# A change to a kernel

A Trainium2 kernel in raw Bass. Each change is traced through the code before it is run; then its result is given, and at the end why.

## The inputs

From the reference program:

~~~python
kernel_name = 'mk_cond_seq_d4_seqx_r4_44f69a'
~~~

The reference program's inputs, by name, type and shape:

~~~text
x: float32 [16, 256, 256]
cond_1024: float32 [16, 256]
L0_cond_wq: float32 [256, 256]
L0_cond_wk: float32 [64, 256]
L0_cond_wv: float32 [64, 256]
L0_cond_wo: float32 [256, 256]
L0_cond_w1: float32 [1024, 256]
L0_cond_b1: float32 [1024]
L0_cond_w2: float32 [256, 1024]
L0_cond_b2: float32 [256]
L0_cond_wc: float32 [1536, 256]
L0_cond_bc: float32 [1536]
L1_cond_Wqkv: float32 [256, 768]
L1_cond_Wproj: float32 [256, 256]
L1_cond_bproj: float32 [256]
L1_cond_W1: float32 [256, 1024]
L1_cond_b1: float32 [1024]
L1_cond_W2: float32 [1024, 256]
L1_cond_b2: float32 [256]
L1_cond_g1: float32 [256]
L1_cond_be1: float32 [256]
L1_cond_g2: float32 [256]
L1_cond_be2: float32 [256]
L1_cond_Wada: float32 [256, 1536]
L1_cond_bada: float32 [1536]
L2_cond_Wqkv: float32 [256, 768]
L2_cond_bqkv: float32 [768]
L2_cond_Wproj: float32 [256, 256]
L2_cond_bproj: float32 [256]
L2_cond_W1: float32 [256, 1024]
L2_cond_b1: float32 [1024]
L2_cond_W2: float32 [1024, 256]
L2_cond_b2: float32 [256]
L2_cond_Wt: float32 [256, 1536]
L2_cond_bt: float32 [1536]
L2_cond_g1: float32 [256]
L2_cond_be1: float32 [256]
L2_cond_g2: float32 [256]
L2_cond_be2: float32 [256]
L3_cond_g1: float32 [256]
L3_cond_g2: float32 [256]
L3_cond_w_qkv: float32 [256, 768]
L3_cond_b_qkv: float32 [768]
L3_cond_w_ao: float32 [256, 256]
L3_cond_b_ao: float32 [256]
L3_cond_w_fc: float32 [256, 2048]
L3_cond_b_fc: float32 [2048]
L3_cond_w_fo: float32 [1024, 256]
L3_cond_b_fo: float32 [256]
L3_cond_w_t1: float32 [256, 512]
L3_cond_b_t1: float32 [512]
L3_cond_w_t2: float32 [256, 1024]
L3_cond_b_t2: float32 [1024]
~~~

## The kernel

This version passes the check below. Parts that the changes do not touch are left out, as marked.

~~~python
import numpy as np
import concourse.bass as bass
from concourse import mybir
from contextlib import ExitStack
F32 = mybir.dt.float32
F32R = mybir.dt.float32r
BF16 = mybir.dt.bfloat16
ALU = mybir.AluOpType
ACT = mybir.ActivationFunctionType
AX = mybir.AxisListType
P = 128
NL = 4
NSEQ = 16
T = 256
D = 256
H = 16
HD = D // H
DFF = 1024
NT = T // P
KD = D // P
NJ = DFF // P
HB = H // 2
STK = 48
ROWS = 64
RING = 4
STACKED = 16 * 4
SCRATCHED = 16 * 6
PRING = 8
NTILE = NL * NSEQ
SCALE = HD ** -0.5
MASKED = -1.0e30
EPS = (1e-5, 1e-5, 1e-5, float(np.finfo(np.float32).eps))
CAUSAL, ROPE = 1, 3
QKV_BIAS = (False, False, True, True)
WQ_COLS = (3 * D, 3 * D, 3 * D, 5 * D)
W1_COLS = (DFF, DFF, DFF, 2 * DFF)
V_SC1, V_SH1, V_SC2, V_SH2, V_G1, V_BE1, V_G2, V_BE2, V_BQ, V_BK, V_BV, V_BQR, V_BKR = range(0, 26, 2)
V_B1 = 26
V_T1 = 42
NVEC = 46
C_S1, C_B1, C_S2, C_B2 = 0, 2, 4, 6
H2T_AT = 8
CHUNK = 1024
def build(nc, a, out):
    ctx = ExitStack()
    with ctx:
        def sb(name, shape, dt=F32):
            return ctx.enter_context(nc.sbuf_tensor(name, shape, dt))
        def sem(name):
            return ctx.enter_context(nc.semaphore(name))
        X = sb("X", [P, NSEQ, NT, D])
        IDENT = sb("IDENT", [P, P])
        IDENTB = sb("IDENTB", [P, P], BF16)
        MASK = sb("MASK", [P, 2, 2, T], BF16)
        ROT = sb("ROT", [P, 2, T])
        VEC = sb("VEC", [P, NL, NVEC])
        COND = sb("COND", [P, NL, 8, NSEQ])
        HALF = sb("HALF", [P, NT])
        WQ = [[sb(f"WQ{p}{x}", [P, KD, max(WQ_COLS[p::2])], F32R) for x in "hl"] for p in range(2)]
        WO = [sb(f"WO{x}", [P, KD, D], F32R) for x in "hl"]
        RAW = [sb(f"RAW{i}", [P, CHUNK // 2]) for i in range(2)]
        XQ = sb("XQ", [P, NT, D])
        TOK = sb("TOK", [P, NT, D])
        ST1, ST2 = sb("ST1", [P, NT, 6]), sb("ST2", [P, NT, 6])
        MV1, MV2 = sb("MV1", [P, NT, 2]), sb("MV2", [P, NT, 2])
        RS1, RS2 = sb("RS1", [P, NT]), sb("RS2", [P, NT])
        TV = sb("TV", [P, NT])
        HF = sb("HF", [P, KD, T])
        H1 = [sb(f"H1{x}", [P, KD, T], F32R) for x in "hl"]
        H2 = [sb(f"H2{x}", [P, KD, T], F32R) for x in "hl"]
        QHL = sb("QHL", [P, 2, KD, T], F32R)
        KHL = sb("KHL", [P, 2, KD, T], F32R)
        QS = sb("QS", [P, HB, T], F32R)
        KS = sb("KS", [P, HB, T], F32R)
        V = sb("V", [P, NT, H, 32])
        NEGM = sb("NEGM", [P, NT, H])
        MT = sb("MT", [H, T], F32R)
        PR = sb("PR", [P, PRING, NT, T])
        OR = sb("OR", [P, 4, T])
        RZ = sb("RZ", [P, NT, H])
        G = sb("G", [P, RING, T])
        GH = [sb(f"GH{x}", [P, RING, T], F32R) for x in "hl"]
        GA = sb("GA", [P, 2, D])
        GM = sb("GM", [P, 2, D])
        B = ctx.enter_context(nc.psum_tensor("B", [P, 8, 512], F32))
        def bank(n, parts=2):
            return B[:, n, :].rearrange("p (a b) -> p a b", a=parts)
        sp_x, sp_const, sp_cw, sp_gs = sem("sp_x"), sem("sp_const"), sem("sp_cw"), sem("sp_gs")
        sp_raw = [sem("sp_raw0"), sem("sp_raw1")]
        sp_ga, sp_gm, sp_scr, sp_stk, sp_mt, sp_out = (sem("sp_" + x) for x in ("ga", "gm", "scr", "stk", "mt", "out"))
        pe_h1, pe_q, pe_k, pe_v, pe_s, pe_mt, pe_st, pe_pv, pe_ot1, pe_ot2, pe_wo, pe_h2, pe_up, pe_dn = (
            sem("pe_" + x) for x in ("h1", "q", "k", "v", "s", "mt", "st", "pv", "ot1", "ot2", "wo", "h2", "up", "dn"))
        ac_h1, ac_v, ac_mt, ac_exp, ac_o, ac_ot, ac_h2, ac_g, ac_w = (
            sem("ac_" + x) for x in ("h1", "v", "mt", "exp", "o", "ot", "h2", "g", "w"))
        dv_st1, dv_mv1, dv_xn1, dv_st2, dv_mv2, dv_xn2, dv_h1, dv_h2, dv_qh, dv_q, dv_kh, dv_k = (
            sem("dv_" + x) for x in ("st1", "mv1", "xn1", "st2", "mv2", "xn2", "h1", "h2", "qh", "q", "kh", "k"))
        dv_max, dv_rz, dv_on, dv_ot, dv_wo, dv_dn, dv_gh, dv_g, dv_rot, dv_rot2 = (
            sem("dv_" + x) for x in ("max", "rz", "on", "ot", "wo", "dn", "gh", "g", "rot", "rot2"))
        po_t1, po_rs1, po_t2, po_rs2, po_h1, po_h2, po_gl, po_xb1, po_x1, po_xb2, po_x2, po_w, po_init = (
            sem("po_" + x) for x in ("t1", "rs1", "t2", "rs2", "h1", "h2", "gl", "xb1", "x1", "xb2", "x2", "w", "init"))
        pc, cc, vc = sem("pe_cond"), sem("ac_cond"), sem("dv_cond")
        dv_init = sem("dv_init")
        q_scr = nc.dram_tensor("q_scratch", [3, HD, HB, KD, T], F32, kind="Internal").ap()
        k_scr = nc.dram_tensor("k_scratch", [3, HD, HB, KD, T], F32, kind="Internal").ap()
        g_scr = nc.dram_tensor("gate_scratch", [NL - 1, NSEQ, 4, D], F32, kind="Internal").ap()
        with ExitStack() as early:
            def esb(name, shape, dt=F32):
                return early.enter_context(nc.sbuf_tensor(name, shape, dt))
            CW = [esb(f"CW{l}", [P, KD, 6 * D]) for l in range(3)]
            CT1 = X[:, 8:10, :, :].rearrange("p s t d -> p s (t d)")
            CT2 = X[:, 10:14, :, :].rearrange("p (k s) t d -> p k (s t d)", k=KD)
            CT = esb("CT", [P, KD, NSEQ])
            SC = esb("SC", [P, KD, NSEQ])
            SLU = esb("SLU", [P, KD, NSEQ])
            Z3 = esb("Z3", [P, KD, NSEQ])
            U = esb("U", [P, 2, NSEQ])
            U2 = esb("U2", [P, 2, NSEQ])
            flat = PR[:].rearrange("p a b c -> p (a b c)")
            GR = flat[0:NSEQ, 0:12 * D].rearrange("p (l r d) -> p l r d", l=NL - 1, r=4)
            RB = [flat[0:NSEQ, 12 * D:16 * D].rearrange("p (r d) -> p r d", r=4), OR[0:NSEQ], G[0:NSEQ]]
# ... lines 121 to 125 left out
            def _(sp):
                sp.dma_start(CT[:], a["c_t"]).then_inc(sp_cw, 16)
                for l in range(3):
                    sp.dma_start(CW[l][:], a[f"cw{l}"].rearrange("(k p) n -> p k n", p=P)).then_inc(sp_cw, 16)
                sp.dma_start(CT1, a["cw_t1"].rearrange("(k p) n -> p k n", p=P)).then_inc(sp_cw, 16)
                sp.dma_start(CT2, a["cw_t2"].rearrange("(k p) n -> p k n", p=P)).then_inc(sp_cw, 16)
                sp.dma_start(VEC[:], a["vec"]).then_inc(sp_cw, 16)
                for l in range(3):
                    sp.dma_start(RB[l], a["rows"][l].partition_broadcast(NSEQ)).then_inc(sp_cw, 16)
                sp.dma_start(IDENT[:], a["ident"]).then_inc(sp_const, 16)
                sp.dma_start(ROT[:], a["rot"]).then_inc(sp_const, 16)
                sp.dma_start(MASK[:], a["mask"]).then_inc(sp_const, 16)
                sp.dma_start(IDENTB[:], a["ident_b"]).then_inc(sp_const, 16)
                x_in = a["x"].rearrange("s (t p) d -> p s t d", p=P)
                sp.dma_start(X[:, 0:8], x_in[:, 0:8]).then_inc(sp_x, 16)
                sp.wait_ge(vc, 10)
                sp.dma_start(g_scr.rearrange("l s r d -> s l r d"), GR).then_inc(sp_gs, 16)
                sp.wait_ge(pc, 5)
                sp.dma_start(X[:, 8:16], x_in[:, 8:16]).then_inc(sp_x, 16)
                sp.wait_ge(sp_gs, 16)
                sp.wait_ge(sp_x, 32)
                sp.wait_ge(sp_const, 64)
            @block.gpsimd
            def _(po):
                nc.gpsimd.memset(HALF[:], -0.5).then_inc(po_init, 1)
                nc.gpsimd.memset(QS[:].bitcast(F32), 0.0).then_inc(po_init, 1)
                nc.gpsimd.memset(KS[:].bitcast(F32), 1.0).then_inc(po_init, 1)
                nc.gpsimd.memset(V[:], 0.0).then_inc(po_init, 1)
                po.wait_ge(po_init, 4)
                nc.gpsimd.memset(V[:, :, :, HD:HD + 1], 1.0).then_inc(po_init, 1)
                po.wait_ge(po_init, 5)
            @block.scalar
            def _(ac):
                ac.wait_ge(sp_cw, 10 * 16)
                nc.scalar.activation(SC[:], CT[:], ACT.Silu).then_inc(cc, 1)
                ac.wait_ge(pc, 1)
                for k in range(KD):
                    nc.scalar.activation(SLU[:, k, :], t1tile[:, KD + k, :], ACT.Silu,
                                         bias=VEC[:, ROPE, V_T1 + KD + k:V_T1 + KD + k + 1]).then_inc(cc, 1)
            @block.tensor
            def _(pe):
                pe.wait_ge(sp_cw, 10 * 16)
                for f in range(2 * KD):
                    for k in range(KD):
                        last = nc.tensor.matmul(t1tile[:, f, :], CT1[:, k, f * P:(f + 1) * P], CT[:, k, :],
                                                start=(k == 0), stop=(k == KD - 1))
                last.then_inc(pc, 1)
                pe.wait_ge(cc, 1)
                for l in range(3):
                    for r, c0 in enumerate((2 * D, 5 * D)):
                        for k in range(KD):
                            last = nc.tensor.matmul(bank(2 + l)[0:NSEQ, r, :], SC[:, k, :], CW[l][:, k, c0:c0 + D],
                                                    start=(k == 0), stop=(k == KD - 1))
                    last.then_inc(pc, 1)
                for l in range(NL):
                    if l == ROPE:
                        pe.wait_ge(vc, 4)
                    w, m = (CT2, Z3) if l == ROPE else (CW[l], SC)
                    for c, c0 in enumerate(starts[l]):
                        for f in range(KD):
                            for k in range(KD):
                                last = nc.tensor.matmul(ctile[:, 8 * l + 2 * c + f, :],
                                                        w[:, k, c0 + f * P:c0 + (f + 1) * P], m[:, k, :],
                                                        start=(k == 0), stop=(k == KD - 1))
                last.then_inc(pc, 1)
            @block.vector
            def _(dv):
                n = [0]
                def chain(ins):
                    n[0] += 1
                    ins.then_inc(dv_init, 1)
                def settle():
                    dv.wait_ge(dv_init, n[0])
                dv.wait_ge(sp_cw, 10 * 16)
                dv.wait_ge(cc, 3)
                for k in range(KD):
                    nc.vector.scalar_tensor_tensor(Z3[:, k, :], t1tile[:, k, :], VEC[:, ROPE, V_T1 + k:V_T1 + k + 1],
                                                   SLU[:, k, :], ALU.add, ALU.mult).then_inc(vc, 2)
                for l in range(3):
                    dv.wait_ge(pc, 2 + l)
                    for r in range(2):
                        chain(nc.vector.tensor_tensor(GR[:, l, 2 * r, :], bank(2 + l)[0:NSEQ, r, :],
                                                      RB[l][:, 2 * r, :], ALU.add))
                settle()
                for l in range(3):
                    for r in range(2):
                        nc.vector.tensor_tensor(GR[:, l, 2 * r + 1, :], GR[:, l, 2 * r, :], RB[l][:, 2 * r + 1, :],
                                                ALU.mult).then_inc(vc, 1)
                dv.wait_ge(pc, 5)
                for l in range(NL):
                    for half, (sc, sh, g, be, cs, cb) in enumerate(((V_SC1, V_SH1, V_G1, V_BE1, C_S1, C_B1),
                                                                   (V_SC2, V_SH2, V_G2, V_BE2, C_S2, C_B2))):
                        for f in range(KD):
                            def vec(c):
                                return VEC[:, l, c + f:c + f + 1]
                            tile = 8 * l + 4 * half + f
                            chain(nc.vector.tensor_scalar(U[:, f, :], ctile[:, tile, :], vec(sc), 1.0, ALU.add, ALU.add))
                            chain(nc.vector.tensor_scalar(U2[:, f, :], ctile[:, tile + KD, :], vec(sh), None, ALU.add))
                            settle()
                            chain(nc.vector.tensor_scalar(COND[:, l, cs + f, :], U[:, f, :], vec(g), None, ALU.mult))
                            chain(nc.vector.scalar_tensor_tensor(COND[:, l, cb + f, :], U[:, f, :], vec(be), U2[:, f, :],
                                                                 ALU.mult, ALU.add))
                            settle()
        W1 = [sb(f"W1{x}", [P, KD, 2 * DFF], F32R) for x in "hl"]
        W2 = [sb(f"W2{x}", [P, NJ, D], F32R) for x in "hl"]
        HC = CHUNK // 2
# ... lines 232 to 287 left out
        def seq(s):
            return slice(s, s + 1) if isinstance(s, int) else bass.ds(s, 1)
        def at_least(eng, s, value):
            if not isinstance(value, int) or value > 0:
                eng.wait_ge(s, value)
        def apart(eng):
            eng.nop(nofuse=True)
        def steps(eng, body):
            t = -2
            for l in range(NL):
                lo = NSEQ * l + 2 + (l in (0, ROPE))
                hi = NSEQ * l + NSEQ - 2
                while t < lo:
                    body(Step(t, None))
                    t += 1
                with eng.Fori(lo, hi) as i:
                    body(Step(i, l))
                t = hi
            while t < NTILE + 2:
                body(Step(t, None))
                t += 1
        block = ctx.enter_context(nc.Block())
        @block.tensor
        def _(pe):
# ... lines 312 to 315 left out
            def project(dst, w, x):
                for k in range(KD):
                    last = product(dst, [v[:, k] for v in w], [v[:, k] for v in x], k == 0, k == KD - 1)
                return last
            def cols(w, c):
                return [v[:, :, c:c + P] for v in w]
            def weights(l, what):
                pe.wait_ge(ac_w, done[l, what])
                pe.wait_ge(po_w, done[l, what])
            def body(s):
                def scores(h):
                    a_, b = s.a, ROWS * (h // HB)
                    if h == 0:
                        pe.wait_ge(sp_stk, STACKED * (a_ + 1))
                        at_least(pe, ac_exp, H * s.na)
                    elif h >= 2:
                        pe.wait_ge(dv_max, H * a_ + h - 1)
                    for i in range(NT):
                        dst = bank(4 + h % 2)[:, i, :]
                        last = nc.tensor.matmul(dst, QS[b:b + STK, h % HB, i * P:(i + 1) * P], KS[b:b + STK, h % HB, :],
                                                start=True, stop=(s.la != CAUSAL))
                        if s.la == CAUSAL:
                            last = nc.tensor.matmul(dst, IDENTB[:], MASK[:, 0, i, :], start=False, stop=True)
                    last.then_inc(pe_s, 1)
                def up(j):
                    m, dst = s.m, bank(3 - j % 2)
                    if j == 0:
                        weights(s.lm, "1")
                        pe.wait_ge(dv_h2, m + 1)
                        pe.wait_ge(po_h2, m + 1)
                        at_least(pe, dv_k, s.nq)
                    elif j == 1:
                        at_least(pe, dv_k, s.nq)
                        at_least(pe, ac_v, s.nq)
                    elif s.lm == ROPE:
                        pe.wait_ge(dv_g, NJ * (m - NSEQ * ROPE) + j - 1)
                    else:
                        pe.wait_ge(ac_g, NJ * m + j - 1)
                    last = project(dst[:, 0, :], cols(W1, j * P), H2)
                    if s.lm == ROPE:
                        last = project(dst[:, 1, :], cols(W1, DFF + j * P), H2)
                    last.then_inc(pe_up, 1)
                def down(j):
                    m = s.m
                    if j == 0:
                        weights(s.lm, "2")
                        at_least(pe, dv_wo, s.r_done)
                        at_least(pe, ac_o, 2 * s.na)
                    pe.wait_ge(dv_gh, NJ * m + j + 1)
                    pe.wait_ge(po_gl, NJ * m + j + 1)
                    for i in range(NT):
                        for n, (x, y) in enumerate(((0, 0), (0, 1), (1, 0))):
                            last = nc.tensor.matmul(bank(7)[:, i, :], GH[x][:, j % RING, i * P:(i + 1) * P],
                                                    W2[y][:, j, :], start=(j == 0 and n == 0 and i == 0),
                                                    stop=(j == NJ - 1 and n == 2), skip_group_check=True)
                    last.then_inc(pe_dn, 1)
                def to_features(dst, src):
                    for f in range(KD):
                        for i in range(NT):
                            last = nc.tensor.transpose(dst[:, f, i * P:(i + 1) * P], src[:, i, f * P:(f + 1) * P], IDENT[:])
                    return last
                def outputs_to_tokens():
                    pe.wait_ge(ac_o, 2 * s.r + 2)
                    at_least(pe, ac_h2, s.nr)
                    at_least(pe, dv_q, s.nq)
                    for i in range(NT):
                        for g in range(4):
                            last = nc.tensor.transpose(bank(i, 4)[:, g, :], OR[:, g, i * P:(i + 1) * P], IDENT[:])
                        last.then_inc(pe_ot1, 1)
                def outputs_to_features():
                    pe.wait_ge(dv_on, 2 * s.r + 2)
                    to_features(bank(6), TOK).then_inc(pe_ot2, 1)
                def output_projection():
                    weights(s.lr, "o")
                    pe.wait_ge(ac_ot, s.r + 1)
                    pe.wait_ge(dv_ot, s.r + 1)
                    for i in range(NT):
                        for k in range(KD):
                            last = product(bank(7)[:, i, :], [x[:, k, i * P:(i + 1) * P] for x in H1],
                                           [w[:, k, :] for w in WO], k == 0, k == KD - 1)
                    last.then_inc(pe_wo, 1)
                def norm_1():
                    pe.wait_ge(dv_xn1, s.q + 1)
                    at_least(pe, dv_q, s.nq)
                    at_least(pe, dv_on, 2 * s.r_done)
                    to_features(bank(1), XQ).then_inc(pe_h1, 1)
                def norm_2():
                    pe.wait_ge(dv_xn2, s.r + 1)
                    to_features(bank(0), TOK).then_inc(pe_h2, 1)
                for j in range(NJ):
                    if s.r is not None:
                        if j == 1:
                            outputs_to_tokens()
                        if j == 3:
                            outputs_to_features()
                        if j == 5:
                            output_projection()
                    if j == 6 and s.q is not None:
                        norm_1()
                    if s.m is not None:
                        up(j)
                        if j >= 6:
                            down(j - 6)
                for h in range(H):
                    if s.a is not None:
                        scores(h)
                    if h % 2 == 1 and h // 2 + 2 < NJ and s.m is not None:
                        down(h // 2 + 2)
                    if h == H2T_AT and s.r is not None:
                        norm_2()
                if s.q is not None:
                    wq, rope = WQ[s.lq % 2], s.lq == ROPE
                    weights(s.lq, "q")
                    pe.wait_ge(dv_h1, s.q + 1)
                    pe.wait_ge(po_h1, s.q + 1)
                    for f in range(KD):
                        last = project(bank(1)[:, f, :], cols(wq, f * P), H1)
                    if rope:
                        at_least(pe, ac_h2, s.r_done)
                        for f in range(KD):
                            last = project(bank(0)[:, f, :], cols(wq, 3 * D + f * P), H1)
                    last.then_inc(pe_q, 1)
                if s.a is not None:
                    pe.wait_ge(dv_max, H * s.a + H)
                    at_least(pe, ac_ot, s.r_done)
                    at_least(pe, dv_ot, s.r_done)
                    for i in range(NT):
                        last = nc.tensor.transpose(B[0:H, 6, i * P:(i + 1) * P], NEGM[:, i, :], IDENT[:])
                    last.then_inc(pe_mt, 1)
                if s.q is not None:
                    if s.m is not None:
                        if s.lm == ROPE:
                            pe.wait_ge(dv_g, NJ * (s.m - NSEQ * ROPE) + NJ)
                        else:
                            pe.wait_ge(ac_g, NJ * s.m + NJ)
                    at_least(pe, ac_v, s.nq)
                    at_least(pe, dv_k, s.nq)
                    for f in range(KD):
                        last = project(bank(3)[:, f, :], cols(wq, D + f * P), H1)
                    if rope:
                        for f in range(KD):
                            last = project(bank(2)[:, f, :], cols(wq, 4 * D + f * P), H1)
                    last.then_inc(pe_k, 1)
                def values():
                    if rope:
                        pe.wait_ge(dv_k, s.q + 1)
                    for i in range(NT):
                        for k in range(KD):
                            last = product(bank(2)[:, i, :], [x[:, k, i * P:(i + 1) * P] for x in H1],
                                           [w[:, k, 2 * D:3 * D] for w in wq], k == 0, k == KD - 1)
                    last.then_inc(pe_v, 1)
                if s.q is not None and (s.a is None or not rope):
                    values()
                if s.a is not None:
                    a_ = s.a
                    def outputs(g):
                        pe.wait_ge(ac_exp, H * a_ + 4 * g + 4)
                        if g == 0:
                            pe.wait_ge(ac_v, a_ + 1)
                            pe.wait_ge(ac_mt, a_ + 1)
                        if g == 2:
                            at_least(pe, dv_dn, s.m_done)
                        for k in range(NT):
                            for j in range(4):
                                h = 4 * g + j
                                last = nc.tensor.matmul(bank(6 + g // 2)[32 * j:32 * j + 32, g % 2, :],
                                                        V[:, k, h, :], PR[:, h % PRING, k, :],
                                                        start=(k == 0), stop=(k == NT - 1))
                        last.then_inc(pe_pv, 1)
                    pe.wait_ge(sp_mt, 32 * (a_ + 1))
                    for h in range(H):
                        b = ROWS * (h // HB)
                        if h >= 2:
                            pe.wait_ge(ac_exp, H * a_ + h - 1)
                        for k in range(NT):
                            dst = bank(4 + h % 2)[:, k, :]
                            last = nc.tensor.matmul(dst, KS[b:b + ROWS, h % HB, k * P:(k + 1) * P],
                                                    QS[b:b + ROWS, h % HB, :], start=True, stop=(s.la != CAUSAL))
                            if s.la == CAUSAL:
                                last = nc.tensor.matmul(dst, IDENTB[:], MASK[:, 1, k, :], start=False, stop=True)
                        last.then_inc(pe_st, 1)
                        if h % 4 == 2 and h > 4:
                            outputs(h // 4 - 1)
                        if h == HB and s.q is not None and rope:
                            values()
                    outputs(3)
            steps(pe, body)
        @block.scalar
        def _(ac):
            def split_hi(l, what):
                for n in range(first[l, what], done[l, what]):
                    ac.wait_ge(sp_raw[n % 2], 16 * (n // 2 + 1))
                    nc.scalar.activation(order[n][1][0], raw_view(n), ACT.Copy).then_inc(ac_w, 1)
            def cond(s, layer, sequence, c):
                return COND[:, layer, c, seq(sequence)]
            def body(s):
                if s.m is None:
                    if s.r is not None:
                        outputs_hi(s)
                    modulate(s, s.q, s.lq, s.sq, 0)
                for j in range(NJ) if s.m is not None else ():
                    m = s.m
                    ac.wait_ge(pe_up, NJ * m + j + 1)
                    if j == 0:
                        at_least(ac, dv_k, s.nq)
                    at_least(ac, dv_gh, NJ * m + j + 1 - RING)
                    at_least(ac, po_gl, NJ * m + j + 1 - RING)
                    if s.lm == ROPE:
                        nc.scalar.activation(G[:, j % RING, :], bank(3 - j % 2)[:, 1, :], ACT.Silu,
                                             bias=VEC[:, ROPE, V_B1 + NJ + j:V_B1 + NJ + j + 1]).then_inc(ac_g, 1)
                    else:
                        nc.scalar.activation(G[:, j % RING, :], bank(3 - j % 2)[:, 0, :], ACT.Gelu,
                                             bias=VEC[:, s.lm, V_B1 + j:V_B1 + j + 1]).then_inc(ac_g, 1)
                    if j == 2 and s.r is not None:
                        outputs_hi(s)
                    if j == 5:
                        modulate(s, s.q, s.lq, s.sq, 0)
                modulate(s, s.r, s.lr, s.sr, 1)
                if s.a is not None:
                    a_ = s.a
                    ac.wait_ge(pe_mt, a_ + 1)
                    at_least(ac, sp_mt, 32 * s.na)
                    nc.scalar.activation(MT[:], B[0:H, 6, 0:T], ACT.Copy).then_inc(ac_mt, 1)
                    for h in range(H):
                        ac.wait_ge(pe_st, H * a_ + h + 1)
                        at_least(ac, pe_pv, 4 * a_ + h // 4 - 1)
                        nc.scalar.activation(PR[:, h % PRING, :, :], bank(4 + h % 2), ACT.Exp, scale=SCALE).then_inc(ac_exp, 1)
                        if h == 12:
                            evacuate(s, 0)
                    evacuate(s, 1)
                if s.q is not None:
                    ac.wait_ge(pe_v, s.q + 1)
                    at_least(ac, pe_pv, 4 * s.a_done)
                    nc.scalar.activation(V[:, :, :, 0:HD], B[:, 2, :].rearrange("p (i h d) -> p i h d", i=NT, h=H),
                                         ACT.Copy).then_inc(ac_v, 1)
                if s.conv_q is not None:
                    split_hi(s.conv_q, "q")
                if s.conv_o is not None:
                    split_hi(s.conv_o, "o")
                if s.conv_12 is not None:
                    split_hi(s.conv_12, "1")
                    split_hi(s.conv_12, "2")
            def outputs_hi(s):
                ac.wait_ge(pe_ot2, s.r + 1)
                at_least(ac, pe_v, s.nq)
                for f in range(KD):
                    if QKV_BIAS[s.lr]:
                        last = nc.scalar.activation(H1[0][:, f, :], bank(6)[:, f, :], ACT.Identity,
                                                    bias=VEC[:, s.lr, V_BV + f:V_BV + f + 1])
                    else:
                        last = nc.scalar.activation(H1[0][:, f, :], bank(6)[:, f, :], ACT.Copy)
                last.then_inc(ac_ot, 1)
            def evacuate(s, half):
                ac.wait_ge(pe_pv, 4 * s.a + 2 * half + 2)
                at_least(ac, pe_ot1, 2 * s.r_done)
                nc.scalar.activation(OR[:, 2 * half:2 * half + 2, :], bank(6 + half), ACT.Copy).then_inc(ac_o, 1)
            def modulate(s, tile, layer, sequence, second):
                if tile is None:
                    return
                if second:
                    nbank, sc, sh, s_pe, s_ac = 0, C_S2, C_B2, pe_h2, ac_h2
                    at_least(ac, dv_h1, s.q_done)
                    at_least(ac, po_h1, s.q_done)
                else:
                    nbank, sc, sh, s_pe, s_ac = 1, C_S1, C_B1, pe_h1, ac_h1
                    at_least(ac, dv_h2, s.nr)
                    at_least(ac, po_h2, s.nr)
                ac.wait_ge(s_pe, tile + 1)
                for f in range(KD):
                    last = nc.scalar.activation(HF[:, f, :], bank(nbank)[:, f, :], ACT.Identity,
                                                bias=cond(s, layer, sequence, sh + f), scale=cond(s, layer, sequence, sc + f))
                last.then_inc(s_ac, 1)
            steps(ac, body)
        @block.vector
        def _(dv):
            def statistics(x, st, mv, s_st, s_mv, n):
                for i in range(NT):
                    last = nc.vector.bn_stats(st[:, i, :], x[i])
                last.then_inc(s_st, 1)
                dv.wait_ge(s_st, n + 1)
                apart(dv)
                for i in range(NT):
                    last = nc.vector.bn_aggr(mv[:, i, :], st[:, i, :])
                last.then_inc(s_mv, 1)
            def normalise(dst, x, mv, rs, s_xn, rms):
                for i in range(NT):
                    if rms:
                        last = nc.vector.tensor_scalar(dst[:, i, :], x[i], rs[:, i:i + 1], None, ALU.mult)
                    else:
                        last = nc.vector.tensor_scalar(dst[:, i, :], x[i], mv[:, i, 0:1], rs[:, i:i + 1],
                                                       ALU.subtract, ALU.mult)
                last.then_inc(s_xn, 1)
            def tokens(sequence):
                return [X[:, seq(sequence), i, :] for i in range(NT)]
            def body(s):
                def maximum(h):
                    a_ = s.a
                    dv.wait_ge(pe_s, H * a_ + h + 1)
                    if h == 0:
                        at_least(dv, pe_mt, s.na)
                    nc.vector.tensor_reduce(NEGM[:, :, h], bank(4 + h % 2), op=ALU.max, axis=AX.X,
                                            negate=True).then_inc(dv_max, 1)
                def hidden(j):
                    m = s.m
                    dv.wait_ge(ac_g, NJ * m + j + 1)
                    if s.lm == ROPE:
                        nc.vector.scalar_tensor_tensor(G[:, j % RING, :], bank(3 - j % 2)[:, 0, :],
                                                       VEC[:, ROPE, V_B1 + j:V_B1 + j + 1], G[:, j % RING, :],
                                                       ALU.add, ALU.mult).then_inc(dv_g, 1)
                        dv.wait_ge(dv_g, NJ * (m - NSEQ * ROPE) + j + 1)
                    at_least(dv, pe_dn, NJ * m + j + 1 - RING)
                    nc.vector.tensor_copy(GH[0][:, j % RING, :], G[:, j % RING, :]).then_inc(dv_gh, 1)
                def split_1():
                    if s.q is None:
                        return
                    dv.wait_ge(ac_h1, s.q + 1)
                    at_least(dv, pe_v, s.nq)
                    at_least(dv, pe_wo, s.r_done)
                    nc.vector.tensor_copy(H1[0][:], HF[:]).then_inc(dv_h1, 1)
                def normalised_outputs():
                    at_least(dv, po_x2, s.nm)
                    for i in range(NT):
                        dv.wait_ge(pe_ot1, 2 * s.r + i + 1)
                        heads = B[:, i, :].rearrange("p (h c) -> p h c", h=H)
                        nc.vector.reciprocal(RZ[:, i, :], heads[:, :, HD]).then_inc(dv_rz, 1)
                        dv.wait_ge(dv_rz, 2 * s.r + i + 1)
                        nc.vector.tensor_tensor(TOK[:, i, :].rearrange("p (h d) -> p h d", h=H), heads[:, :, 0:HD],
                                                RZ[:, i, :].unsqueeze(2).to_broadcast([P, H, HD]),
                                                ALU.mult).then_inc(dv_on, 1)
                def outputs_lo():
                    dv.wait_ge(ac_ot, s.r + 1)
                    if QKV_BIAS[s.lr]:
                        for f in range(KD):
                            last = nc.vector.scalar_tensor_tensor(H1[1][:, f, :], bank(6)[:, f, :],
                                                                  VEC[:, s.lr, V_BV + f:V_BV + f + 1],
                                                                  H1[0][:, f, :].bitcast(F32), ALU.add, ALU.subtract)
                    else:
                        last = nc.vector.tensor_tensor(H1[1][:], bank(6), H1[0][:].bitcast(F32), ALU.subtract)
                    last.then_inc(dv_ot, 1)
                if s.r is not None:
                    normalised_outputs()
                for j in range(NJ):
                    if s.m is not None and j < 6:
                        hidden(j)
                    if s.r is not None:
                        if j == 0:
                            outputs_lo()
                        if j == 2:
                            dv.wait_ge(pe_wo, s.r + 1)
                            multiply(s, bank(7), GA, sp_ga, s.r, s.lr).then_inc(dv_wo, 1)
                split_1()
                for h in range(H):
                    if s.a is not None:
                        maximum(h)
                    if s.m is not None and h in (0, 1):
                        hidden(6 + h)
                    if s.r is not None:
                        if h == 1:
                            dv.wait_ge(po_x1, s.r + 1)
                            statistics(tokens(s.sr), ST2, MV2, dv_st2, dv_mv2, s.r)
                        if h == 5:
                            dv.wait_ge(po_rs2, s.r + 1)
                            normalise(TOK, tokens(s.sr), MV2, RS2, dv_xn2, s.lr == ROPE)
                        if h == 12:
                            dv.wait_ge(ac_h2, s.r + 1)
                            at_least(dv, pe_up, NJ * s.m_done)
                            nc.vector.tensor_copy(H2[0][:], HF[:]).then_inc(dv_h2, 1)
                if s.m is not None:
                    dv.wait_ge(pe_dn, NJ * s.m + NJ)
                    at_least(dv, pe_h2, s.r_done)
                    multiply(s, bank(7), GM, sp_gm, s.m, s.lm).then_inc(dv_dn, 1)
                if s.q is not None:
                    split_qk(s, pe_q, QHL, 1, 0, V_BQ, V_BQR, dv_qh, dv_q, 0)
                    split_qk(s, pe_k, KHL, 3, 2, V_BK, V_BKR, dv_kh, dv_k, 1)
                if s.n is not None:
                    if s.ln > 0:
                        dv.wait_ge(po_x2, s.n - (NSEQ - 1))
                    statistics(tokens(s.sn), ST1, MV1, dv_st1, dv_mv1, s.n)
                    dv.wait_ge(po_rs1, s.n + 1)
                    at_least(dv, pe_h1, s.q_done)
                    normalise(XQ, tokens(s.sn), MV1, RS1, dv_xn1, s.ln == ROPE)
            def multiply(s, src, rows, s_rows, n, layer):
                if layer == ROPE:
                    return nc.vector.tensor_copy(TOK[:], src)
                dv.wait_ge(s_rows, 16 * (n + 1))
                return nc.vector.tensor_tensor(TOK[:], src, rows[:, 0:1, :].to_broadcast([P, NT, D]), ALU.mult)
            def split_qk(s, s_pe, dst, nbank, nswap, vb, vbr, s_hi, s_lo, which):
                dv.wait_ge(s_pe, s.q + 1)
                at_least(dv, sp_scr, SCRATCHED * s.nq)
                if s.lq == ROPE:
                    if s.m is not None:
                        dv.wait_ge(po_gl, NJ * s.m_done)
                    if which == 1:
                        dv.wait_ge(dv_q, s.q + 1)
                    r = s.q - NSEQ * ROPE
                    for c, nb, b in ((0, nbank, vb), (1, nswap, vbr)):
                        for f in range(KD):
                            last = nc.vector.scalar_tensor_tensor(G[:, 2 * c + f, :], bank(nb)[:, f, :],
                                                                  VEC[:, ROPE, b + f:b + f + 1], ROT[:, c, :],
                                                                  ALU.add, ALU.mult)
                    last.then_inc(dv_rot, 1)
                    dv.wait_ge(dv_rot, 2 * r + which + 1)
                    nc.vector.tensor_tensor(G[:, 0:2, :], G[:, 0:2, :], G[:, 2:4, :], ALU.add).then_inc(dv_rot2, 1)
                    dv.wait_ge(dv_rot2, 2 * r + which + 1)
                    nc.vector.tensor_copy(dst[:, 0], G[:, 0:2, :]).then_inc(s_hi, 1)
                    dv.wait_ge(s_hi, s.q + 1)
                    nc.vector.tensor_tensor(dst[:, 1], G[:, 0:2, :], dst[:, 0].bitcast(F32), ALU.subtract).then_inc(s_lo, 1)
                elif QKV_BIAS[s.lq]:
                    for f in range(KD):
                        last = nc.vector.tensor_scalar(dst[:, 0, f, :], bank(nbank)[:, f, :],
                                                       VEC[:, s.lq, vb + f:vb + f + 1], None, ALU.add)
                    last.then_inc(s_hi, 1)
                    dv.wait_ge(s_hi, s.q + 1)
                    for f in range(KD):
                        last = nc.vector.scalar_tensor_tensor(dst[:, 1, f, :], bank(nbank)[:, f, :],
                                                              VEC[:, s.lq, vb + f:vb + f + 1],
                                                              dst[:, 0, f, :].bitcast(F32), ALU.add, ALU.subtract)
                    last.then_inc(s_lo, 1)
                else:
                    nc.vector.tensor_copy(dst[:, 0], bank(nbank)).then_inc(s_hi, 1)
                    dv.wait_ge(s_hi, s.q + 1)
                    nc.vector.tensor_tensor(dst[:, 1], bank(nbank), dst[:, 0].bitcast(F32), ALU.subtract).then_inc(s_lo, 1)
            steps(dv, body)
        @block.gpsimd
        def _(po):
# ... lines 741 to 745 left out
            def rstd(mv, rs, s_mv, s_t, s_rs, n, layer):
                po.wait_ge(s_mv, n + 1)
                if layer == ROPE:
                    nc.gpsimd.tensor_tensor(TV[:], mv[:, :, 0], mv[:, :, 0], ALU.mult).then_inc(s_t, 1)
                    po.wait_ge(s_t, n + 2 * (n - NSEQ * ROPE) + 1)
                    nc.gpsimd.tensor_tensor(TV[:], TV[:], mv[:, :, 1], ALU.add).then_inc(s_t, 1)
                    po.wait_ge(s_t, n + 2 * (n - NSEQ * ROPE) + 2)
                    apart(po)
                    nc.gpsimd.tensor_scalar(TV[:], TV[:], EPS[layer], None, ALU.add).then_inc(s_t, 1)
                    po.wait_ge(s_t, n + 2 * (n - NSEQ * ROPE) + 3)
                else:
                    apart(po)
# ... lines 758 to 764 left out
            def residual_1(s):
# ... lines 766 to 772 left out
                apart(po)
                nc.gpsimd.tensor_tensor(x, x, TOK[:], ALU.add).then_inc(po_x1, 1)
            def body(s):
                for j in range(NJ):
                    if s.m is not None:
                        po.wait_ge(dv_gh, NJ * s.m + j + 1)
                        nc.gpsimd.tensor_tensor(GH[1][:, j % RING, :], G[:, j % RING, :], GH[0][:, j % RING, :].bitcast(F32),
                                                ALU.subtract).then_inc(po_gl, 1)
# ... lines 781 to 784 left out
                if s.r is not None:
                    rstd(MV2, RS2, dv_mv2, po_t2, po_rs2, s.r, s.lr)
                    po.wait_ge(ac_h2, s.r + 1)
                    po.wait_ge(dv_h2, s.r + 1)
                    nc.gpsimd.tensor_tensor(H2[1][:], HF[:], H2[0][:].bitcast(F32), ALU.subtract).then_inc(po_h2, 1)
                if s.m is not None:
                    m, xm = s.m, x_of(s.sm)
                    po.wait_ge(dv_xn2, m + 1)
                    po.wait_ge(sp_gm, 16 * (m + 1))
                    apart(po)
# ... lines 795 to 797 left out
                    apart(po)
                    nc.gpsimd.tensor_tensor(xm, xm, TOK[:], ALU.add).then_inc(po_x2, 1)
                if s.n is not None:
                    rstd(MV1, RS1, dv_mv1, po_t1, po_rs1, s.n, s.ln)
# ... lines 802 to 808 left out
            def low_1(s):
                if s.q is None:
                    return
                po.wait_ge(dv_h1, s.q + 1)
                nc.gpsimd.tensor_tensor(H1[1][:], HF[:], H1[0][:].bitcast(F32), ALU.subtract).then_inc(po_h1, 1)
            steps(po, body)
        @block.sync
        def _(sp):
            def hold(s, value):
                at_least(sp, s, value)
                apart(sp)
            def load_raw(l, what):
                for n in range(first[l, what], done[l, what]):
                    if n >= 2:
                        hold(po_w, n - 1)
                    sp.dma_start(raw_view(n), order[n][0]).then_inc(sp_raw[n % 2], 16)
            def rows(dst, layer, sequence, half):
                if layer == ROPE:
                    return dst[:], a["rows_last"][half].partition_broadcast(P)
                src = g_scr[layer, seq(sequence), 2 * half:2 * half + 2, :].rearrange("a r d -> (a r) d")
                return dst[:], src.partition_broadcast(P)
            def store(s, tile, sequence):
                hold(po_x2, tile + 1)
                o = out[seq(sequence), :, :].rearrange("a (t p) d -> p (a t) d", p=P)
                sp.dma_start(o, X[:, seq(sequence), :, :].rearrange("p a t d -> p (a t) d")).then_inc(sp_out, 16)
            def body(s):
                if s.r is not None:
                    hold(dv_wo, s.nr)
                    hold(po_xb1, s.nr)
                    sp.dma_start(*rows(GA, s.lr, s.sr, 0)).then_inc(sp_ga, 16)
                if s.m is not None:
                    hold(dv_dn, s.nm)
                    hold(po_xb2, s.nm)
                    sp.dma_start(*rows(GM, s.lm, s.sm, 1)).then_inc(sp_gm, 16)
                    if s.lm == ROPE and not (isinstance(s.m, int) and s.m == NSEQ * ROPE):
                        store(s, s.m - 1, s.sm - 1)
                if s.a is not None:
                    hold(ac_mt, s.a + 1)
                    for half in range(2):
                        row = ROWS * half + STK
                        sp.dma_start(QS[row:row + 1, :, :].bitcast(F32),
                                     MT[HB * half:HB * half + HB, :].bitcast(F32)).then_inc(sp_mt, 16)
                if s.q is not None:
                    hold(sp_stk, STACKED * s.nq)
                    for s_dv, src, scr, ranks in ((dv_q, QHL, q_scr, (0, 1, 0)), (dv_k, KHL, k_scr, (0, 0, 1))):
                        hold(s_dv, s.q + 1)
                        for r, x in enumerate(ranks):
                            sp.dma_start(scr[r].rearrange("d h f n -> h d (f n)"),
                                         src[:, x].rearrange("p f n -> p (f n)").bitcast(F32)).then_inc(sp_scr, 16)
                    hold(sp_scr, SCRATCHED * (s.q + 1))
                    hold(pe_st, H * s.a_done)
                    for scr, dst in ((q_scr, QS), (k_scr, KS)):
                        for half in range(2):
                            b = ROWS * half
                            sp.dma_start(dst[b:b + STK, :, :].bitcast(F32),
                                         scr[:, :, :, half, :].rearrange("r d h n -> (r d) h n")).then_inc(sp_stk, 16)
                if s.conv_q is not None:
                    load_raw(s.conv_q, "q")
                if s.conv_o is not None:
                    load_raw(s.conv_o, "o")
                if s.conv_12 is not None:
                    load_raw(s.conv_12, "1")
                    load_raw(s.conv_12, "2")
            steps(sp, body)
            store(None, NTILE - 1, NSEQ - 1)
            sp.wait_ge(sp_out, 16 * NSEQ)
def lay_out(i):
    g = {k: np.asarray(v) for k, v in i.items()}
    d = {"x": g["x"]}
    def cols(v):
        return np.asarray(v).reshape(-1, P).T
# ... lines 880 to 883 left out
    def spread(w):
        return np.repeat(w.T.reshape(D, 4, 1, HD), rep, axis=2).reshape(D, D)
# ... lines 886 to 911 left out
    for l, bq in ((2, g["L2_cond_bqkv"]), (3, g["L3_cond_b_qkv"])):
        for c, v in zip((V_BQ, V_BK, V_BV), bq.reshape(3, D)):
            put(l, c, v)
    put(3, V_BQR, g["L3_cond_b_qkv"][0:D][swap])
    put(3, V_BKR, g["L3_cond_b_qkv"][D:2 * D][swap])
    for l, v in enumerate((g["L0_cond_b1"], g["L1_cond_b1"], g["L2_cond_b1"], g["L3_cond_b_fc"])):
        put(l, V_B1, v)
# ... lines 919 to 937 left out
def kernel(**inputs):
# ... lines 939 to 942 left out
    aps = {k[3:]: nc.dram_tensor(k, v.shape, mybir.dt.from_np(v.dtype), kind="ExternalInput").ap() for k, v in arrays.items()}
    out = nc.dram_tensor("out", (NSEQ, T, D), F32, kind="ExternalOutput").ap()
# ... lines 945 to 947 left out
~~~

## The check

Each version is built for the chip and then run in the instruction-level simulator with its race detector on. The run must end, and the outputs must be finite and agree with the reference within bounds. A version can fail by a data race, a semaphore race, a deadlock, NaN or inf, wrong values, a read of memory that it has not written, or a refusal by the build. The simulator fills memory that was never written with NaN and refuses most reads of bytes that still belong to an earlier tile.

## Change 1, to the kernel above

~~~diff
--- before.py
+++ after.py
@@ -39,7 +39,7 @@
 V_T1 = 42
 NVEC = 46
 C_S1, C_B1, C_S2, C_B2 = 0, 2, 4, 6
-H2T_AT = 8
+NORM2_AT, VALUES_AT = 5, 8
 CHUNK = 1024
 def build(nc, a, out):
     ctx = ExitStack()
@@ -400,29 +400,40 @@
                     at_least(pe, dv_on, 2 * s.r_done)
                     to_features(bank(1), XQ).then_inc(pe_h1, 1)
                 def norm_2():
+                    at_least(pe, dv_q, s.q_done)
                     pe.wait_ge(dv_xn2, s.r + 1)
                     to_features(bank(0), TOK).then_inc(pe_h2, 1)
+                def early_scores(upto):
+                    while s.a is not None and at[0] < upto:
+                        scores(at[0])
+                        at[0] += 1
+                at = [0]
                 for j in range(NJ):
                     if s.r is not None:
                         if j == 1:
                             outputs_to_tokens()
-                        if j == 3:
+                        if j == 2:
                             outputs_to_features()
-                        if j == 5:
+                        if j == 4:
                             output_projection()
-                    if j == 6 and s.q is not None:
+                    if j == 5 and s.q is not None:
                         norm_1()
                     if s.m is not None:
                         up(j)
-                        if j >= 6:
-                            down(j - 6)
-                for h in range(H):
-                    if s.a is not None:
-                        scores(h)
-                    if h % 2 == 1 and h // 2 + 2 < NJ and s.m is not None:
-                        down(h // 2 + 2)
-                    if h == H2T_AT and s.r is not None:
-                        norm_2()
+                        if j >= 4:
+                            early_scores(j - 3)
+                        if j == 5:
+                            down(0)
+                            early_scores(2)
+                            down(1)
+                        elif j > 5:
+                            down(j - 4)
+                            early_scores(2 * j - 9)
+                if s.m is not None:
+                    for j in range(4, NJ):
+                        early_scores(3 * j - 7)
+                        down(j)
+                early_scores(H)
                 if s.q is not None:
                     wq, rope = WQ[s.lq % 2], s.lq == ROPE
                     weights(s.lq, "q")
@@ -431,7 +442,7 @@
                     for f in range(KD):
                         last = project(bank(1)[:, f, :], cols(wq, f * P), H1)
                     if rope:
-                        at_least(pe, ac_h2, s.r_done)
+                        at_least(pe, ac_h2, s.nr)
                         for f in range(KD):
                             last = project(bank(0)[:, f, :], cols(wq, 3 * D + f * P), H1)
                     last.then_inc(pe_q, 1)
@@ -496,9 +507,13 @@
                         last.then_inc(pe_st, 1)
                         if h % 4 == 2 and h > 4:
                             outputs(h // 4 - 1)
-                        if h == HB and s.q is not None and rope:
+                        if h == VALUES_AT and s.q is not None and rope:
                             values()
+                        if h == NORM2_AT and s.r is not None:
+                            norm_2()
                     outputs(3)
+                elif s.r is not None:
+                    norm_2()
             steps(pe, body)
         @block.scalar
         def _(ac):
@@ -526,11 +541,12 @@
                     else:
                         nc.scalar.activation(G[:, j % RING, :], bank(3 - j % 2)[:, 0, :], ACT.Gelu,
                                              bias=VEC[:, s.lm, V_B1 + j:V_B1 + j + 1]).then_inc(ac_g, 1)
-                    if j == 2 and s.r is not None:
+                    if j == 1 and s.r is not None:
                         outputs_hi(s)
                     if j == 5:
                         modulate(s, s.q, s.lq, s.sq, 0)
-                modulate(s, s.r, s.lr, s.sr, 1)
+                if s.a is None:
+                    modulate(s, s.r, s.lr, s.sr, 1)
                 if s.a is not None:
                     a_ = s.a
                     ac.wait_ge(pe_mt, a_ + 1)
@@ -540,6 +556,8 @@
                         ac.wait_ge(pe_st, H * a_ + h + 1)
                         at_least(ac, pe_pv, 4 * a_ + h // 4 - 1)
                         nc.scalar.activation(PR[:, h % PRING, :, :], bank(4 + h % 2), ACT.Exp, scale=SCALE).then_inc(ac_exp, 1)
+                        if h == NORM2_AT + 2:
+                            modulate(s, s.r, s.lr, s.sr, 1)
                         if h == 12:
                             evacuate(s, 0)
                     evacuate(s, 1)
@@ -654,39 +672,43 @@
                     last.then_inc(dv_ot, 1)
                 if s.r is not None:
                     normalised_outputs()
+                at = [0]
+                def early_maxima(upto):
+                    while s.a is not None and at[0] < upto:
+                        maximum(at[0])
+                        at[0] += 1
                 for j in range(NJ):
-                    if s.m is not None and j < 6:
+                    if s.m is not None:
+                        if j >= 4:
+                            early_maxima((1, 2, 4, 6)[j - 4])
                         hidden(j)
                     if s.r is not None:
                         if j == 0:
                             outputs_lo()
-                        if j == 2:
+                        if j == 3:
                             dv.wait_ge(pe_wo, s.r + 1)
                             multiply(s, bank(7), GA, sp_ga, s.r, s.lr).then_inc(dv_wo, 1)
-                split_1()
-                for h in range(H):
-                    if s.a is not None:
-                        maximum(h)
-                    if s.m is not None and h in (0, 1):
-                        hidden(6 + h)
-                    if s.r is not None:
-                        if h == 1:
-                            dv.wait_ge(po_x1, s.r + 1)
-                            statistics(tokens(s.sr), ST2, MV2, dv_st2, dv_mv2, s.r)
-                        if h == 5:
-                            dv.wait_ge(po_rs2, s.r + 1)
-                            normalise(TOK, tokens(s.sr), MV2, RS2, dv_xn2, s.lr == ROPE)
-                        if h == 12:
-                            dv.wait_ge(ac_h2, s.r + 1)
-                            at_least(dv, pe_up, NJ * s.m_done)
-                            nc.vector.tensor_copy(H2[0][:], HF[:]).then_inc(dv_h2, 1)
+                    if j == 5:
+                        split_1()
+                early_maxima(H)
+                if s.r is not None:
+                    dv.wait_ge(po_x1, s.r + 1)
+                    statistics(tokens(s.sr), ST2, MV2, dv_st2, dv_mv2, s.r)
+                if s.q is not None:
+                    split_qk(s, pe_q, QHL, 1, 0, V_BQ, V_BQR, dv_qh, dv_q, 0)
+                if s.r is not None:
+                    dv.wait_ge(po_rs2, s.r + 1)
+                    normalise(TOK, tokens(s.sr), MV2, RS2, dv_xn2, s.lr == ROPE)
+                if s.q is not None:
+                    split_qk(s, pe_k, KHL, 3, 2, V_BK, V_BKR, dv_kh, dv_k, 1)
+                if s.r is not None:
+                    dv.wait_ge(ac_h2, s.r + 1)
+                    at_least(dv, pe_up, NJ * s.m_done)
+                    nc.vector.tensor_copy(H2[0][:], HF[:]).then_inc(dv_h2, 1)
                 if s.m is not None:
                     dv.wait_ge(pe_dn, NJ * s.m + NJ)
                     at_least(dv, pe_h2, s.r_done)
                     multiply(s, bank(7), GM, sp_gm, s.m, s.lm).then_inc(dv_dn, 1)
-                if s.q is not None:
-                    split_qk(s, pe_q, QHL, 1, 0, V_BQ, V_BQR, dv_qh, dv_q, 0)
-                    split_qk(s, pe_k, KHL, 3, 2, V_BK, V_BKR, dv_kh, dv_k, 1)
                 if s.n is not None:
                     if s.ln > 0:
                         dv.wait_ge(po_x2, s.n - (NSEQ - 1))
@@ -856,9 +878,10 @@
                             sp.dma_start(scr[r].rearrange("d h f n -> h d (f n)"),
                                          src[:, x].rearrange("p f n -> p (f n)").bitcast(F32)).then_inc(sp_scr, 16)
                     hold(sp_scr, SCRATCHED * (s.q + 1))
-                    hold(pe_st, H * s.a_done)
-                    for scr, dst in ((q_scr, QS), (k_scr, KS)):
-                        for half in range(2):
+                    for half in range(2):
+                        if s.a is not None:
+                            hold(pe_st, H * s.a + HB * (half + 1))
+                        for scr, dst in ((q_scr, QS), (k_scr, KS)):
                             b = ROWS * half
                             sp.dma_start(dst[b:b + STK, :, :].bitcast(F32),
                                          scr[:, :, :, half, :].rearrange("r d h n -> (r d) h n")).then_inc(sp_stk, 16)
~~~

### Trace

1. Hunks, in order.
- `H2T_AT` becomes `NORM2_AT, VALUES_AT = 5, 8`.
- PE: `norm_2` (bank 0) gains a `dv_q` wait. `early_scores` spreads banks 4/5 scores between `up`/`down`. `outputs_to_features`, `output_projection` and `norm_1` each move one j earlier.
- PE: the rope q projection into bank 0 waits `ac_h2, s.nr` instead of `s.r_done`.
- PE: `values` and `norm_2` sit in the S^T loop, with an `elif` for no `a`.
- ACT: `outputs_hi` moves to j=1. The second `modulate` follows exp 7 when `a` exists.
- DVE: maxima are interleaved with `hidden`. `dv_wo` moves to j=3 and `split_1` to j=5. Statistics, q split, normalise, k split, H2 copy and GM multiply then follow.
- SP: QS/KS restacking is gated per half on `pe_st`.

2. Step indices. `steps` runs t from -2 to 65, giving n=t+2, q=t+1, a=t, r=t-1, m=t-2. The uses fit `s.nX` as the count before this step and `s.X_done` as the count including it. Step, `stage`, `split_lo`, `residual_1` and part of the Pool body are partly left out, and the placement of Pool's two helper calls is not shown.

3. PE order with all stages present:
- up0; tokens, up1; features, up2; up3.
- projection, up4, S0; norm_1, up5, S1, D0, D1.
- up6, S2, D2; up7, S3, D3, S4.
- D4, S5-7, D5, S8-10, D6, S11-13, D7, S14-15.

Each score and each down occurs once: `at[0]` ends at 16 and downs run 0 to 7. With m absent, `early_scores(H)` does all the scores.

4. Can the start of the step lock? DVE first waits `pe_ot1`, issued before up1. ACT runs gelu 0 and gelu 1 (`pe_up` 8m+2), then waits `pe_ot2`. PE issues that before up2 and after `dv_on`, which DVE posts before anything else. DVE's `outputs_lo` follows hidden(0) and `ac_ot`. Up2 needs `ac_g` 8m+1, already given. No cycle.

5. Does `dv_wo` at j=3 lock? DVE runs hidden(3), which needs up3, then waits `pe_wo`. The projection precedes up4 and needs only `ac_ot` and `dv_ot`. In ROPE, up4 needs `dv_g` 3, from hidden(0..2). D0 waits `dv_wo, s.r_done`, posted before max 0. If Pool blocks in the residual at any j, even after gl(0), hidden(3) still proceeds: G slot 3 is fresh and its `pe_dn` threshold is 8m. Closed.

6. Middle of the loop, ring 4:
- DVE j=4: max 0 needs S0 (after up4); hidden(4) needs `pe_dn` 8m+1, which is D0.
- j=5: max 1 needs S1, issued before D0. Hidden(5) needs D1. D1 needs `po_gl` 8m+2 and `dv_gh` 8m+2, the second from hidden(1), the first from Pool after it.
- `split_1` needs `ac_h1`: norm_1 precedes up5, and ACT modulates after gelu 5.

Max 1 does not wait behind D0, so this holds.

7. Are the maxima at j=6 ahead of PE's scores? `(1, 2, 4, 6)` asks for maxima 2 and 3 before hidden(6). S3 follows D2 and up7. D2 needs `dv_gh` 8m+3. Up7 needs `ac_g` 8m+6, or in ROPE `dv_g` 6, given by hidden(5). None of them needs hidden(6). S2 and S3 need `dv_max` 16a+1 and 16a+2, the second posted by max 1.

8. At j=7, maxima 4 and 5 need S4 (after D3, `dv_gh` 8m+4) and S5 (after D4, `dv_gh` 8m+5). Both hidden copies are done. Hidden(7) then needs D3. S7 needs `dv_max` 16a+6, posted before hidden(7). D6 and D7 follow scores whose maxima come after hidden(7) on DVE. Of the scores they follow only S up to 13, and from head 2 on score h waits for maximum h-2. No cycle.

9. Scores start earlier: are banks 4/5 and QS/KS free? `scores(0)` waits `ac_exp, H * s.na`, so every previous exp has been read out, bank 5 included. It also waits `sp_stk` 64(a+1), meaning all four DMAs of 16. The Trainium skill says of DMA that only the full count means all data landed; 64 is the full count for the four.

10. Does per-half restacking overwrite live rows? Half 0 writes partitions 0-47 after `pe_st` 16a+8. S^T heads 0-7 read `KS[b:b+ROWS]` at partitions 0-63 and are complete by then. Heads 8-15 read 64-127. Half 1 waits 16a+16. All scores of tile a precede the first S^T, and the Trainium skill says TensorE matmuls complete in program order. At t=-1 `a` is None and no reader exists. Row 48 lies outside b:b+48.

11. Bank 0 under ROPE. Its q projection now precedes `norm_2`. Token transposes in bank 0 were read by DVE before `dv_on`, which `norm_1` awaited with `2 * s.r_done`; the previous norm_2 image is covered by `ac_h2, s.nr`. Then `norm_2` could overwrite the swap half while the q split reads it. `at_least(pe, dv_q, s.q_done)` closes that: `dv_q` comes after `dv_rot`. The next token transposes wait `ac_h2, s.nr`.

12. Tail chain: DVE statistics need `po_x1`; the q split needs `pe_q`, after all scores; normalise needs `po_rs2`, which Pool posts before waiting `ac_h2`; the k split needs `pe_k`. PE posts `pe_q` and `pe_k` before the S^T loop, and of these the q split and normalise need only the first, so norm_2 at h=5 can be served. Rope `values` at h=8 waits `dv_k`, already independent of norm_2. ACT modulates after exp 7 (`pe_st` 16a+8, past h=5). H2 copy and `dv_dn` follow, and outputs(2) at h=14 waits `dv_dn`. Exp 8 needs `pe_pv` 4a+1, from outputs(0) at h=6. This ordering terminates.

13. TOK, HF, G. Normalise overwrites TOK after `po_x1`; GM multiply waits `pe_h2, s.r_done`. HF is rewritten after `dv_h1` and `po_h1`, and next step's first modulate waits `dv_h2` and `po_h2`. The rope split writes G after `po_gl, NJ * s.m_done`, and next step's ACT waits `dv_k, s.nq`. H2 copy keeps `pe_up` m_done.

14. Edges. At t=64, a and q are None: `elif s.r` runs norm_2, and ACT's early modulate waits only for it. At t=1, m is None: ACT does `outputs_hi`, then `modulate`, and `split_1` at j=5 gets `ac_h1`. At t=65 only m runs. Bank 7: projection follows `ac_o` 2r+2, D0 follows `dv_wo` and `ac_o`, outputs(2) follows `dv_dn`. Operands are the previous ones, on the same engines.

15. Weighing: no fault was found in the printed lines. The riskiest new access is norm_2 into bank 0 after the rope q projection, closed by the `dv_q` wait; next is the half restack, closed by `H * s.a + HB * (half + 1)`. The remaining risk is Pool's unseen lines. The forecast is a pass.

Verdict before the run: it passes the check (chance of passing: 85 in 100).

### Result

The version passed the check.

## Why change 1 passed

A near version deadlocked:

~~~text
DeadlockException: Deadlock detected!
simulate(): machine quiescent with 30 timeline(s) still parked — deadlock:
  core 0 I-12425: parked on SemWait { wait: SyncWait { sync_type: semaphore, id: 125, ant_name: Some("pe_dn"), wait_mode: sem_ge_imm, wait_value: Some(2), wait_reg: None }, receive_overhead_ns: 7 }
  core 0 I-15493: parked on SemWait { wait: SyncWait { sync_type: semaphore, id: 153, ant_name: Some("dv_gh"), wait_mode: sem_ge_imm, wait_value: Some(6), wait_reg: None }, receive_overhead_ns: 35 }
[cut]
~~~

From that version to this one (the hunks that bear on the fault; 4 others are left out):

~~~diff
--- before.py
+++ after.py
@@ -421,15 +420,18 @@
                         norm_1()
                     if s.m is not None:
-                        if j < NJ:
-                            up(j)
-                            if j >= SCORES_AT:
-                                early_scores(at[0] + 1)
-                        if j >= 5:
-                            down(j - 5)
-                            early_scores(at[0] + 1)
-                for j in range(5, NJ):
-                    if s.m is not None:
+                        up(j)
+                        if j >= 4:
+                            early_scores(j - 3)
+                        if j == 5:
+                            down(0)
+                            early_scores(2)
+                            down(1)
+                        elif j > 5:
+                            down(j - 4)
+                            early_scores(2 * j - 9)
+                if s.m is not None:
+                    for j in range(4, NJ):
+                        early_scores(3 * j - 7)
                         down(j)
-                    early_scores(at[0] + 2)
                 early_scores(H)
                 if s.q is not None:
@@ -678,7 +680,7 @@
                 for j in range(NJ):
                     if s.m is not None:
+                        if j >= 4:
+                            early_maxima((1, 2, 4, 6)[j - 4])
                         hidden(j)
-                        if j >= 5:
-                            early_maxima(at[0] + 1 + (j > 5))
                     if s.r is not None:
                         if j == 0:
~~~

The likeliest break is the interleaving of PE's scores with downs against DVE's maxima with `hidden`. `hidden(j)` waits `pe_dn` for `down(j - 4)`. From head 2 on, `scores(h)` waits `dv_max`, that is, `maximum(h - 2)`. That pair of waits in the code is the deciding rule.

The value of `SCORES_AT` in the near version is not printed. At 4, PE's order is up5, S1, D0, S2, up6, S3, D1; at 5 it is up5, S0, D0, S1, up6, S2, D1. DVE runs `hidden(5)` before its first maximum. `hidden(5)` needs D1. D1 stands behind S2, and S2 needs maximum 0, which stands behind `hidden(5)`. The first parked wait, `pe_dn` at 2, is `hidden(5)` at m=0. The `dv_gh` wait at 6 is likely Pool waiting for that same copy. PE's own wait is in the cut part; from the code it would be `dv_max` at 33 (a=2).

In the passing version `early_maxima((1, 2, 4, 6)[j - 4])` runs before `hidden(j)`, so maxima 0 and 1 precede `hidden(5)`. On PE, `down(0)`, `early_scores(2)`, `down(1)` put D1 ahead of S2. The later pairs hold too: `hidden(6)` needs D2, behind S2, with maxima 0 to 3 already run. `hidden(7)` needs D3, behind S3.

On a chip. No chip run of this version is shown, and a pass in the simulator leaves that open.

The trace in hindsight. Steps 6 to 8 decided it. They set the score, down, maximum and `hidden` orders side by side and found no wait pointing backwards. The near version deadlocked on the pair step 6 covers, `hidden(5)` and D1.

Step 14 is false in "waits only for it": the second `modulate` also waits `dv_h1` and `po_h1` at `s.q_done`. Both come from earlier steps at t=64, so termination stands.

Step 6 is false in "Max 1 does not wait behind D0": on DVE, maximum 1 follows `hidden(4)`, which waits for D0. The order holds because D0 and S1 need no later maximum. Step 5 is false in "needs only `ac_ot` and `dv_ot`": `output_projection` first calls `weights(s.lr, "o")`, which waits `ac_w` and `po_w`. Step 4 is false in "DVE first waits `pe_ot1`": `normalised_outputs` first waits `po_x2` at `s.nm`, a count from earlier steps.

The other numbers recount correctly. Steps 2, 5 and 12 lean on left-out lines: Step, and Pool's residual and its place. The pass settles those doubts for the simulator.

To carry over. When two engines' in-order queues interleave two chains that wait on each other, write both orders side by side and check that what each wait needs is not queued behind an instruction waiting on the waiter's own later work. Here that means `down(j - 4)` for `hidden(j)` and `maximum(h - 2)` for `scores(h)`.
